# PE filler matmuls in steps without dense work, and an earlier place for the variance step in the Pool loop

A Trainium2 kernel in raw Bass, reviewed for correctness before it was run.

## The reference

~~~python
import numpy as np
import jax
import jax.numpy as jnp
def _softmax(x, axis=-1):
    return jax.nn.softmax(x, axis=axis)
def _gelu(x):
    return jax.nn.gelu(x, approximate=True)
def _silu(x):
    return jax.nn.silu(x)
def _sigmoid(x):
    return jax.nn.sigmoid(x)
def _layernorm(x, axis=-1, eps=1e-05):
    m = jnp.mean(x, axis=axis, keepdims=True)
    v = jnp.var(x, axis=axis, keepdims=True)
    return (x - m) / jnp.sqrt(v + eps)
def _scatter_add(tgt, idx, src, axis=0):
    return tgt.at[idx].add(src)
def _segment_sum(src, seg, n):
    return jax.ops.segment_sum(src, seg, n)
kernel_name = 'mk_seq_postln_d1_jaxref_r8_22b81a'
def setup_inputs(seed: int=0):
    np.random.seed(seed)
    _w = jnp.asarray
    def _L0_attn_setup():
        import jax, jax.numpy as jnp
        import numpy as np
        DIM = 512
        N_HEADS = 32
        N_KV_HEADS = 8
        HEAD_DIM = DIM // N_HEADS
        N_REP = N_HEADS // N_KV_HEADS
        ROPE_BASE = 500000.0
        B, S = (2, 256)
        def _rope_cos_sin(seq_len, head_dim):
            inv_freq = 1.0 / ROPE_BASE ** (jnp.arange(0, head_dim, 2, dtype=jnp.float32) / head_dim)
            t = jnp.arange(seq_len, dtype=jnp.float32)
            freqs = jnp.outer(t, inv_freq)
            return (jnp.cos(freqs), jnp.sin(freqs))
        def _apply_rope(x, cos, sin):
            half = x.shape[-1] // 2
            x1, x2 = (x[..., :half], x[..., half:])
            return jnp.concatenate([x1 * cos - x2 * sin, x2 * cos + x1 * sin], axis=-1)
        key = jax.random.key(seed)
        k1, k2, k3 = jax.random.split(key, 3)
        x = jax.random.normal(k1, (B, S, DIM), dtype=jnp.float32)
        qkv_out = (N_HEADS + 2 * N_KV_HEADS) * HEAD_DIM
        w_qkv = jax.random.normal(k2, (qkv_out, DIM), dtype=jnp.float32) * DIM ** (-0.5)
        w_o = jax.random.normal(k3, (DIM, DIM), dtype=jnp.float32) * DIM ** (-0.5)
        return {'x': x, 'w_qkv': w_qkv, 'w_o': w_o}
    _L0_attn_in = _L0_attn_setup()
    def _L0_ffn_setup():
        import jax, jax.numpy as jnp
        import numpy as np
        B, S, D, O, E, R = (4, 256, 512, 512, 8, 16)
        SCALING = 32.0 / 16.0
        MAX_THRESHOLD = 0.125
        key = jax.random.key(seed)
        ks = jax.random.split(key, 8)
        return {'x': jax.random.normal(ks[0], (B, S, D), jnp.float32), 'W_base': jax.random.normal(ks[1], (O, D), jnp.float32) * (1.0 / np.sqrt(D)), 'b_base': jax.random.normal(ks[2], (O,), jnp.float32) * 0.02, 'W_gate': jax.random.normal(ks[3], (E, D), jnp.float32) * (1.0 / np.sqrt(D)), 'W_thr': jax.random.normal(ks[4], (D,), jnp.float32) * (1.0 / np.sqrt(D)), 'b_thr': jax.random.normal(ks[5], (1,), jnp.float32) * 0.02, 'A_w': jax.random.normal(ks[6], (E, R, D), jnp.float32) * (1.0 / np.sqrt(D)), 'B_w': jax.random.normal(ks[7], (E, O, R), jnp.float32) * (1.0 / np.sqrt(R))}
    _L0_ffn_in = _L0_ffn_setup()
    _d = {'L0_attn_x': _L0_attn_in['x'], 'L0_attn_w_qkv': _L0_attn_in['w_qkv'], 'L0_attn_w_o': _L0_attn_in['w_o'], 'L0_ffn_W_base': _L0_ffn_in['W_base'], 'L0_ffn_b_base': _L0_ffn_in['b_base'], 'L0_ffn_W_gate': _L0_ffn_in['W_gate'], 'L0_ffn_W_thr': _L0_ffn_in['W_thr'], 'L0_ffn_b_thr': _L0_ffn_in['b_thr'], 'L0_ffn_A_w': _L0_ffn_in['A_w'], 'L0_ffn_B_w': _L0_ffn_in['B_w']}
    _x0 = _d['L0_attn_x']
    _d['L0_attn_x'] = jax.random.normal(jax.random.fold_in(jax.random.key(seed), 1), (4, 256, 512), dtype=_x0.dtype)
    del _x0
    return _d
def reference(L0_attn_x, L0_attn_w_qkv, L0_attn_w_o, L0_ffn_W_base, L0_ffn_b_base, L0_ffn_W_gate, L0_ffn_W_thr, L0_ffn_b_thr, L0_ffn_A_w, L0_ffn_B_w):
    def _L0_attn_ref(x, w_qkv, w_o):
        import jax, jax.numpy as jnp
        import numpy as np
        DIM = 512
        N_HEADS = 32
        N_KV_HEADS = 8
        HEAD_DIM = DIM // N_HEADS
        N_REP = N_HEADS // N_KV_HEADS
        ROPE_BASE = 500000.0
        B, S = (2, 256)
        def _rope_cos_sin(seq_len, head_dim):
            inv_freq = 1.0 / ROPE_BASE ** (jnp.arange(0, head_dim, 2, dtype=jnp.float32) / head_dim)
            t = jnp.arange(seq_len, dtype=jnp.float32)
            freqs = jnp.outer(t, inv_freq)
            return (jnp.cos(freqs), jnp.sin(freqs))
        def _apply_rope(x, cos, sin):
            half = x.shape[-1] // 2
            x1, x2 = (x[..., :half], x[..., half:])
            return jnp.concatenate([x1 * cos - x2 * sin, x2 * cos + x1 * sin], axis=-1)
        batch, seq_len, _ = x.shape
        qkv = jnp.einsum('bsd,od->bso', x, w_qkv)
        q_size = N_HEADS * HEAD_DIM
        kv_size = N_KV_HEADS * HEAD_DIM
        q = qkv[:, :, :q_size].reshape(batch, seq_len, N_HEADS, HEAD_DIM).transpose(0, 2, 1, 3)
        k = qkv[:, :, q_size:q_size + kv_size].reshape(batch, seq_len, N_KV_HEADS, HEAD_DIM).transpose(0, 2, 1, 3)
        v = qkv[:, :, q_size + kv_size:].reshape(batch, seq_len, N_KV_HEADS, HEAD_DIM).transpose(0, 2, 1, 3)
        cos, sin = _rope_cos_sin(seq_len, HEAD_DIM)
        cos = cos[None, None]
        sin = sin[None, None]
        q = _apply_rope(q, cos, sin)
        k = _apply_rope(k, cos, sin)
        k = jnp.repeat(k, N_REP, axis=1)
        v = jnp.repeat(v, N_REP, axis=1)
        scale = 1.0 / np.sqrt(HEAD_DIM).astype(np.float32)
        scores = jnp.einsum('bhqd,bhkd->bhqk', q, k) * scale
        causal = jnp.tril(jnp.ones((seq_len, seq_len), dtype=bool))
        scores = jnp.where(causal, scores, jnp.finfo(scores.dtype).min)
        attn = jax.nn.softmax(scores, axis=-1)
        out = jnp.einsum('bhqk,bhkd->bhqd', attn, v)
        out = out.transpose(0, 2, 1, 3).reshape(batch, seq_len, N_HEADS * HEAD_DIM)
        return jnp.einsum('bso,do->bsd', out, w_o)
    def _L0_ffn_ref(x, W_base, b_base, W_gate, W_thr, b_thr, A_w, B_w):
        import jax, jax.numpy as jnp
        import numpy as np
        B, S, D, O, E, R = (4, 256, 512, 512, 8, 16)
        SCALING = 32.0 / 16.0
        MAX_THRESHOLD = 0.125
        base = jnp.einsum('bsd,od->bso', x, W_base) + b_base
        xf = x.reshape(-1, D)
        gate = jax.nn.softmax(xf @ W_gate.T, axis=-1)
        thr = jax.nn.sigmoid(xf @ W_thr + b_thr[0]) * MAX_THRESHOLD
        adapted = gate - thr[:, None]
        selected = (adapted >= 0).astype(x.dtype)
        w = adapted * selected
        wsum = jnp.sum(w, axis=-1, keepdims=True)
        wsum = jnp.where(wsum == 0, jnp.ones_like(wsum), wsum)
        w = w / wsum
        h = jnp.einsum('nd,erd->ner', xf, A_w)
        moe = jnp.einsum('ner,ne,eor->no', h, w, B_w) * SCALING
        return base + moe.reshape(base.shape)
    x = L0_attn_x
    x = _layernorm(x + _L0_attn_ref(x, L0_attn_w_qkv, L0_attn_w_o), axis=-1)
    x = _layernorm(x + _L0_ffn_ref(x, L0_ffn_W_base, L0_ffn_b_base, L0_ffn_W_gate, L0_ffn_W_thr, L0_ffn_b_thr, L0_ffn_A_w, L0_ffn_B_w), axis=-1)
    return x
_drawn_inputs = setup_inputs
def setup_inputs(seed=0):
    import zlib
    import numpy as np
    out = dict(_drawn_inputs(seed))
    spreads = {}
    factors = {'L0_ffn_b_base': 5.53}
    for name, (base, spread) in spreads.items():
        noise = np.random.default_rng([zlib.crc32(name.encode()), seed]).standard_normal(out[name].shape)
        drawn = base * np.exp(spread * noise) if base else spread * noise
        out[name] = jnp.asarray(drawn.astype(out[name].dtype))
    for name, factor in factors.items():
        out[name] = (out[name] * factor).astype(out[name].dtype)
    return out
~~~

## The kernel before

This version passed the check below.

Parts that the change does not touch are left out, as marked.

~~~python
from contextlib import ExitStack
import math
import concourse.bass as bass
from concourse import mybir
F32 = mybir.dt.float32
F32R = mybir.dt.float32r
BF16 = mybir.dt.bfloat16
F16 = mybir.dt.float16
ALU = mybir.AluOpType
ACT = mybir.ActivationFunctionType
AX = mybir.AxisListType
P = 128
B, S, D = 4, 256, 512
NT = S // P
KC = D // P
G, R, DH = 8, 4, 16
H = G * R
QK = (R + 1) * P
QKV = QK + G * DH
E, LR = 8, 16
AG = E * LR + E + 2
EPS = 1e-5
SCALING = 2.0
MAX_THRESHOLD = 0.125
SCALE = 1.0 / math.sqrt(DH)
LIFT = math.log(1024.0) / SCALE
Q_PARTS = (0, 1, 0, 1, 2, 0)
K_PARTS = (0, 0, 1, 1, 0, 2)
ROWS = 16 * len(Q_PARTS)
VC = 3 * DH + 1
UNITS = B * G
PCOLS = R * S + R * P
MASKED = -1e37
WARM_UP = 56
PROBS = 3
V_RING = 3
LAG_ST, LAG_SPLIT, LAG_PV, LAG_GATHER = 6, 7, 8, 8
STEPS = UNITS + 2 * G + 2
def build(nc, xT, x, wqkv, wo, wb, ag, bw, bbase, bthr, tab, out):
    ctx = ExitStack()
    with ctx:
        def sb(name, shape, dt):
            return ctx.enter_context(nc.sbuf_tensor(name, shape, dt))
        def sem(name):
            return ctx.enter_context(nc.semaphore(name))
        raw = sb("raw", [P, 3 * QKV], F32)
        s_buf, y_buf = (raw[:, i * NT * D:(i + 1) * NT * D].rearrange("p (t d) -> p t d", t=NT) for i in range(2))
        wq_hi, wq_lo = (sb(n, [P, KC, QKV], F32R) for n in ("wq_hi", "wq_lo"))
        wo_hi, wo_lo = (sb(n, [P, KC, D], F32R) for n in ("wo_hi", "wo_lo"))
        wb_hi, wb_lo = (sb(n, [P, KC, D], F32R) for n in ("wb_hi", "wb_lo"))
        ag_hi, ag_lo = (sb(n, [P, KC, AG], F32R) for n in ("ag_hi", "ag_lo"))
        bw_hi, bw_lo = (sb(n, [P, D], F32R) for n in ("bw_hi", "bw_lo"))
        xT_raw = sb("xT_raw", [P, KC, S], F32)
        xT_hi, xT_lo = (sb(n, [P, KC, S], F32R) for n in ("xT_hi", "xT_lo"))
        x_tok = sb("x_tok", [P, NT, D], F32)
        swapped = sb("swapped", [P, 2 * S], F32)
        roped_cos = sb("roped_cos", [P, 2 * S], F32)
        qk = sb("qk", [P, R + 1, S], F32)
        part = [sb(f"part{i}", [P, R + 1, S], BF16) for i in range(3)]
        q_aug = [sb(f"q_aug{i}", [ROWS + 2, H, S], BF16) for i in range(2)]
        k_aug = [sb(f"k_aug{i}", [ROWS + 2, G, S], BF16) for i in range(2)]
        v_aug = sb("v_aug", [P, V_RING, NT, G, VC], BF16)
        v_rest = sb("v_rest", [P, NT, G, DH], F32)
        neg_max = sb("neg_max", [P, 2, NT, 4 * R], F32)
        m_part = [sb(f"m_part{i}", [NT * 4 * R, P], BF16) for i in range(2)]
        prob = sb("prob", [P, PROBS, PCOLS], F32)
        p1 = sb("p1", [P, 2, PCOLS], F16)
        p2 = sb("p2", [P, 2, PCOLS], F16)
        o_sum = sb("o_sum", [P, 2, NT * R, DH], F32)
        o_inv = sb("o_inv", [P, 2, NT * R], F32)
        attn = sb("attn", [P, NT, D], F32)
        aT_hi, aT_lo = (sb(n, [P, NT, KC, P], F32R) for n in ("aT_hi", "aT_lo"))
        stats = sb("stats", [P, NT, 6], F32)
        mean_var = sb("mean_var", [P, NT, 2], F32)
        var_eps = sb("var_eps", [P, NT], F32)
        rstd = sb("rstd", [P, NT], F32)
        shift = sb("shift", [P, NT], F32)
        h_raw = sb("h_raw", [P, NT, AG], F32)
        neg_top = sb("neg_top", [P, NT], F32)
        gate_e = sb("gate_e", [P, NT, E], F32)
        gate_c = sb("gate_c", [P, 2, NT], F32)
        gate_r = sb("gate_r", [P, 2, NT], F32)
        gate_t = sb("gate_t", [P, NT], F32)
        gate_w = sb("gate_w", [P, NT, E], F32)
        w_sum = sb("w_sum", [P, NT], F32)
        w_inv = sb("w_inv", [P, NT], F32)
        h_w = sb("h_w", [P, NT, E * LR], F32)
        hT_hi, hT_lo = (sb(n, [P, NT, P], F32R) for n in ("hT_hi", "hT_lo"))
        ident = sb("ident", [P, P], F32)
        ident_b = sb("ident_b", [P, P], BF16)
        mask_b = sb("mask_b", [P, P], BF16)
        b_row = sb("b_row", [P, D], F32)
        b_thr = sb("b_thr", [P, 1], F32)
        tables = sb("tables", [P, 2, S], F32)
        half = sb("half", [P, NT], F32)
        score = [ctx.enter_context(nc.psum_tensor(f"score{i}", [P, 512], F32)) for i in range(2)]
        st_a = ctx.enter_context(nc.psum_tensor("st_a", [P, 1024], F32))
        st_b = ctx.enter_context(nc.psum_tensor("st_b", [P, 512], F32))
        o_ps = ctx.enter_context(nc.psum_tensor("o_ps", [P, 512], F32))
        acc = ctx.enter_context(nc.psum_tensor("acc", [P, 512], F32))
        turn_ps = ctx.enter_context(nc.psum_tensor("turn", [P, 512], F32))
        o_view = o_ps[:, 0:NT * R * VC].rearrange("p (n c) -> p n c", c=VC)
        raw_in = [sem(f"raw_in{i}") for i in range(4)]
        raw_hi = sem("raw_hi")
        raw_lo = sem("raw_lo")
        xT_in, x_in, small_in = sem("xT_in"), sem("x_in"), sem("small_in")
        xT_hi_done, xT_lo_done = sem("xT_hi_done"), sem("xT_lo_done")
        consts, ones = sem("consts"), sem("ones")
        acc_full, acc_free = sem("acc_full"), sem("acc_free")
        turn_full, turn_free = sem("turn_full"), sem("turn_free")
        swap_done, rope_done, rest_done = sem("swap_done"), sem("rope_done"), sem("rest_done")
        v_step = sem("v_step")
        part_done = [sem(f"part_done{i}") for i in range(3)]
        aug_in = [sem(f"aug_in{i}") for i in range(2)]
        max_in = [sem(f"max_in{i}") for i in range(2)]
        score_full, score_free = sem("score_full"), sem("score_free")
        st_full, exp_done, masked, p1_done = sem("st_full"), sem("exp_done"), sem("masked"), sem("p1_done")
        p2_dve, p2_pool = sem("p2_dve"), sem("p2_pool")
        pv_done, o_evac, o_scaled = sem("pv_done"), sem("o_evac"), sem("o_scaled")
        turn_hi = sem("turn_hi")
        stat_done, rstd_done, ln_done, yb_done = sem("stat_done"), sem("rstd_done"), sem("ln_done"), sem("yb_done")
# ... lines 122 to 124 left out
        ACC, TURN = ("qkv", "wo", "adapt", "ffn"), ("max", "attnT", "yT", "hT")
        def qkv_steps(b):
            return {1: (-1, 1, 2), 2: (5, 7, 9), 3: (14, 15, 16)}[b]
        def tasks(j):
            todo = []
            for b in range(B):
# ... lines 131 to 142 left out
                }.get(j, [])
            if j % 4 == 0 and 0 < j <= UNITS:
                todo.insert(0, ("max", (j - 1) // G, (j // 4 - 1) % 2))
            return todo
        def turns(j, late):
            now = [t for t in tasks(j) if t[0] in TURN]
            return [t for t in now if (t[0] + str(t[2]) in ("attnT0", "yT1", "hT1")) == late]
        def dense_of(j):
            return [t for t in tasks(j) if t[0] in ACC]
        prologue = [("qkv", 0, i) for i in range(3)]
        order = prologue + [t for j in range(-1, STEPS) for t in dense_of(j)]
        order += [t for j in range(STEPS) for late in (False, True) for t in turns(j, late)]
        def nth(task, kinds):
            return sum(t[0] in kinds for t in order[:order.index(task)])
# ... lines 157 to 168 left out
        def bank(task):
            return {("qkv", 0, 1): st_b, ("qkv", 0, 2): o_ps}.get(task, acc)
        block = ctx.enter_context(nc.Block())
        @block.sync
        def _(sp):
# ... lines 174 to 209 left out
            for j in range(STEPS):
# ... lines 211 to 223 left out
                for b in range(1, B):
                    if j == (G * (b - 1) + 5 if b > 1 else qkv_steps(b)[2] + 2):
                        fill_aug(b)
                for kind, b, t in dense_of(j - 1):
                    if kind == "ffn":
                        sp.wait_ge(ln_done, 4 * b + 2 + t + 1)
# ... lines 230 to 233 left out
        def _(pe):
# ... lines 235 to 242 left out
            def dense_quarter(task, q):
# ... lines 244 to 279 left out
                else:
# ... lines 281 to 287 left out
                    if kind == "ffn" and q == KC - 1:
                        pe.wait_ge(turn_free, nth(("hT", b, t), TURN) + 1)
                        last = three(acc[:, :], hT_hi[:, t, :], hT_lo[:, t, :], bw_hi[:, :], bw_lo[:, :], False, True)
                if q == 3:
                    last.then_inc(acc_full, 1)
            def scores(u, n):
                b, g = divmod(u, G)
                if g == 0 and n == 0:
                    pe.wait_ge(aug_in[b % 2], 16 * 12 * (b // 2 + 1))
                    if b == 0:
                        pe.wait_ge(consts, 3)
                q, k = q_aug[b % 2], k_aug[b % 2]
                t, heads = ((0, (0, 1, 2, 3)), (1, (0, 1)), (1, (2, 3)))[n]
                use = 3 * u + n
                if use >= 2:
                    pe.wait_ge(score_free, use - 1)
                width = (t + 1) * P
                for i, r in enumerate(heads):
                    pe.matmul(score[use % 2][:, i * width:(i + 1) * width],
                              q[0:ROWS, R * g + r, t * P:(t + 1) * P], k[0:ROWS, g, 0:width],
                              start=True, stop=False)
                    last = pe.matmul(score[use % 2][:, (i + 1) * width - P:(i + 1) * width],
                                     ident_b[:, :], mask_b[:, :], start=False, stop=True)
                last.then_inc(score_full, 1)
            def scores_t(u, late):
                b, g = divmod(u, G)
                if g % 4 == 0 and not late:
                    n = 2 * b + g // 4
                    pe.wait_ge(max_in[n % 2], 64 * (n // 2 + 1))
                if u == 0:
                    pe.wait_ge(ones, 2)
                if u:
                    pe.wait_ge(exp_done, 2 * u if late else 2 * u - 1)
                q, k = q_aug[b % 2], k_aug[b % 2]
                if late:
                    last = pe.matmul(st_b[:, :], k[:, g, P:S], q[:, R * g:R * g + R, P:S], start=True, stop=True)
                else:
                    for i in range(2):
                        last = pe.matmul(st_a[:, i * 512:(i + 1) * 512], k[:, g, 0:P],
                                         q[:, R * g + 2 * i:R * g + 2 * i + 2, :], start=True, stop=True)
                last.then_inc(st_full, 1)
            def values(u):
                b, g = divmod(u, G)
                i = u % 2
                pe.wait_ge(p1_done, u + 1)
                pe.wait_ge(p2_dve, u + 1)
                pe.wait_ge(p2_pool, u + 1)
                if g == 0:
                    pe.wait_ge(v_step, 3 * (b + 1))
                if u == 0:
                    pe.wait_ge(ones, 3)
                if u:
                    pe.wait_ge(o_evac, 2 * u)
                v = [v_aug[:, b % V_RING, t, g, :] for t in range(NT)]
                for t in range(NT):
                    for r in range(R):
                        dst = o_view[:, R * t + r, :]
                        at = [(r * S + t * P, 0)] + ([(R * S + r * P, 1)] if t else [])
                        for c, kb in at:
                            for pp in (p1, p2):
                                last = pe.matmul(dst, pp[:, i, c:c + P], v[kb], start=(kb == 0 and pp is p1),
                                                 stop=((c, kb) == at[-1] and pp is p2))
                last.then_inc(pv_done, 1)
            def max_turn(b, half_):
                take(("max", b, half_), TURN, turn_full, turn_free)
                pe.wait_ge(score_free, 3 * 4 * (2 * b + half_ + 1))
                pe.transpose(turn_ps[0:NT * 4 * R, 0:P], neg_max[:, half_, :, :].rearrange("p t h -> p (t h)"),
                             ident[:, :]).then_inc(turn_full, 1)
            def turn_rows(task, src, ready, count):
                take(task, TURN, turn_full, turn_free)
                pe.wait_ge(ready, count)
                for k in range(KC):
                    last = pe.transpose(turn_ps[:, k * P:(k + 1) * P], src[:, k * P:(k + 1) * P], ident[:, :])
                last.then_inc(turn_full, 1)
            def turn(task):
                kind, b, t = task
                if kind == "max":
                    max_turn(b, t)
                if kind == "attnT":
                    turn_rows(task, attn[:, t, :], o_scaled, G * (b + 1))
                if kind == "yT":
                    turn_rows(task, y_buf[:, t, :], ln_done, 4 * b + t + 1)
                if kind == "hT":
                    take(task, TURN, turn_full, turn_free)
                    pe.wait_ge(hw_done, b + 1)
                    pe.transpose(turn_ps[:, 0:P], h_w[:, t, :], ident[:, :]).then_inc(turn_full, 1)
            def dense(j, q):
                for task in tasks(j):
                    if task[0] in ACC:
                        dense_quarter(task, q)
            pe.wait_ge(consts, 2)
            for _ in range(WARM_UP):
                pe.matmul(score[0][:, 0:P], ident_b[:, :], ident_b[:, :], start=True, stop=True)
            for i in range(3):
                for q in range(4):
                    dense_quarter(("qkv", 0, i), q)
            for q in range(4):
                dense(-1, q)
            for j in range(STEPS):
                first, second, third = j < UNITS, 0 <= j - LAG_ST < UNITS, 0 <= j - LAG_PV < UNITS
                if second:
                    scores_t(j - LAG_ST, False)
                    scores_t(j - LAG_ST, True)
                if first:
                    scores(j, 0)
                if first:
                    scores(j, 1)
                if third:
                    values(j - LAG_PV)
                for task in turns(j, False):
                    turn(task)
                dense(j, 0)
                dense(j, 1)
                if first:
                    scores(j, 2)
                dense(j, 2)
                dense(j, 3)
                for task in turns(j, True):
                    turn(task)
        @block.scalar
        def _(act):
            def high(n):
                act.wait_ge(raw_in[slot(n)], arrived(n))
                _, cols, hi, _, scale = chunks[n]
                act.activation(hi, raw_slot[slot(n)][:, 0:cols], ACT.Copy, scale=scale).then_inc(raw_hi, 1)
            def x_high(b):
                act.wait_ge(xT_in, 16 * (b + 1))
                if b:
                    act.wait_ge(acc_full, nth(("qkv", b - 1, 2), ACC) + 1)
                act.activation(xT_hi[:, :, :], xT_raw[:, :, :], ACT.Copy).then_inc(xT_hi_done, 1)
            def qkv(b, i):
                acc = bank(("qkv", b, i))
                act.wait_ge(acc_full, nth(("qkv", b, i), ACC) + 1)
                n = 3 * b + i
                if n:
                    act.wait_ge(rope_done, n)
                w = 2 * S if i < 2 else S
                act.activation(swapped[0:64, 0:w], acc[64:128, 0:w], ACT.Copy).then_inc(swap_done, 1)
                act.activation(swapped[64:128, 0:w], acc[0:64, 0:w], ACT.Copy).then_inc(swap_done, 1)
                if i == 2:
                    if b >= V_RING:
                        act.wait_ge(pv_done, G * (b - V_RING + 1))
                    v = v_aug[:, b % V_RING, :, :, :]
                    src = acc[:, S:2 * S].rearrange("p (t g d) -> p t g d", t=NT, g=G)
                    act.activation(v[:, :, :, 0:DH], src, ACT.Copy).then_inc(v_step, 1)
            def v_second(b):
                act.wait_ge(acc_free, nth(("qkv", b, 2), ACC) + 1)
                act.activation(v_aug[:, b % V_RING, :, :, DH:2 * DH], v_rest[:, :, :, :], ACT.Copy).then_inc(v_step, 1)
            def exps(u, late):
                i = u % PROBS
                if not late:
                    if u >= PROBS:
                        act.wait_ge(p2_dve, u - PROBS + 1)
                        act.wait_ge(p2_pool, u - PROBS + 1)
                    act.wait_ge(st_full, 2 * u + 1)
                    act.activation(prob[:, i, 0:R * S], st_a[:, :], ACT.Exp, scale=SCALE).then_inc(exp_done, 1)
                else:
                    act.wait_ge(st_full, 2 * u + 2)
                    act.activation(prob[:, i, R * S:PCOLS], st_b[:, :], ACT.Exp, scale=SCALE).then_inc(exp_done, 1)
            def first_part(u):
                i = u % 2
                act.wait_ge(masked, 2 * u + 2)
                if u >= 2:
                    act.wait_ge(pv_done, u - 1)
                act.activation(p1[:, i, :], prob[:, u % PROBS, :], ACT.Copy).then_inc(p1_done, 1)
            def turned(task):
                kind, b, t = task
                act.wait_ge(turn_full, nth(task, TURN) + 1)
                if kind == "attnT" and b:
                    act.wait_ge(acc_full, nth(("ffn", b - 1, t), ACC) + 1)
                if kind == "yT":
                    act.wait_ge(acc_full, nth(("wo", b, t), ACC) + 1)
                act.activation(aT_hi[:, t, :, :].rearrange("p k q -> p (k q)"), turn_ps[:, :], ACT.Copy).then_inc(turn_hi, 1)
            def h_turned(task):
                kind, b, t = task
                act.wait_ge(turn_full, nth(task, TURN) + 1)
                if b:
                    act.wait_ge(acc_full, nth(("ffn", b - 1, t), ACC) + 1)
                act.activation(hT_hi[:, t, :], turn_ps[:, 0:P], ACT.Copy).then_inc(turn_hi, 1)
            def adapt(task):
                kind, b, t = task
                act.wait_ge(acc_full, nth(task, ACC) + 1)
                if b:
                    act.wait_ge(hw_done, b)
                act.activation(h_raw[:, :, :], acc[:, :].rearrange("p (t n) -> p t n", t=NT)[:, :, 0:AG],
                               ACT.Copy).then_inc(acc_free, 1)
            def normalize(n, src, dst, t):
                act.wait_ge(rstd_done, n + 1)
                act.activation(dst, src, ACT.Identity, bias=shift[:, t:t + 1],
                               scale=rstd[:, t:t + 1]).then_inc(ln_done, 1)
            def turn(task):
                if task[0] in ("attnT", "yT"):
                    turned(task)
                if task[0] == "hT":
                    h_turned(task)
            def gate(b):
                act.wait_ge(gate_dve, b + 1)
                if b == 0:
                    act.wait_ge(consts, 4)
                for t in range(NT):
                    act.activation(gate_e[:, t, :], h_raw[:, t, E * LR:E * LR + E], ACT.Exp, bias=neg_top[:, t:t + 1],
                                   accum_out=gate_c[:, 0, t:t + 1]).then_inc(gate_act, 1)
                act.activation(gate_c[:, 1, :], h_raw[:, :, AG - 2], ACT.Exp, scale=-1.0,
                               bias=b_thr[:, 0:1]).then_inc(gate_act, 1)
            def tiles_of(i):
# ... lines 493 to 501 left out
            def split_probabilities(j):
                if 0 <= j - LAG_SPLIT < UNITS:
                    first_part(j - LAG_SPLIT)
            x_high(0)
# ... lines 506 to 518 left out
            for j in range(STEPS):
                before = dense_of(j - 1)
                for task in turns(j - 1, True):
                    turn(task)
                if j < UNITS:
                    split_probabilities(j)
                for kind, b, t in before:
                    if kind == "qkv":
                        qkv(b, t)
                    if kind == "adapt":
                        adapt((kind, b, t))
                if 0 <= j - LAG_ST < UNITS:
                    exps(j - LAG_ST, False)
                if 0 <= j - LAG_ST < UNITS:
                    exps(j - LAG_ST, True)
                if j >= UNITS:
                    split_probabilities(j)
                for task in turns(j, False):
                    turn(task)
                for kind, b, t in dense_of(j - 2):
                    if kind == "qkv":
                        split_first(b, t)
                for kind, b, t in before:
# ... lines 542 to 547 left out
                    if kind == "qkv" and t == 2:
                        v_second(b)
                for kind, b, t in dense_of(j - 2):
                    if kind == "qkv":
                        split_second(b, t)
# ... lines 553 to 559 left out
        def _(dve):
# ... lines 561 to 594 left out
            def maximum(u, i):
# ... lines 596 to 603 left out
                dve.tensor_reduce(neg_max[:, n % 2, t, at:at + heads],
                                  score[use % 2][:, :].rearrange("p (h k) -> p h k", h=heads), AX.X, ALU.max,
                                  negate=True).then_inc(score_free, 1)
            def max_parts(b, half_):
                n = 2 * b + half_
# ... lines 609 to 658 left out
            def gate_top(b):
                dve.wait_ge(acc_free, nth(("adapt", b, 0), ACC) + 1)
                dve.tensor_reduce(neg_top[:, :], h_raw[:, :, E * LR:E * LR + E], AX.X, ALU.max,
                                  negate=True).then_inc(gate_dve, 1)
            def gate_one(b):
                dve.wait_ge(gate_act, 3 * (b + 1))
# ... lines 665 to 708 left out
            for i in range(2):
                dve.memset(k_aug[i][ROWS:ROWS + 2, :, :], 1.0).then_inc(ones, 1)
            dve.memset(v_aug[:, :, :, :, 3 * DH:VC], 1.0).then_inc(ones, 1)
            x_low(0)
            for n in range(KC):
# ... lines 714 to 719 left out
            for j in range(STEPS):
                first = j < UNITS
                gates = [b for kind, b, t in dense_of(j - 1) if kind == "adapt"]
                for task in dense_of(j - 1):
                    if task[0] in ("wo", "ffn"):
                        statistics(task)
                for task in turns(j - 1, True):
                    turn(task)
                if first:
                    maximum(j, 0)
                for kind, b, t in dense_of(j - 1):
                    if kind == "qkv":
                        qkv(b, t)
                for b in gates:
                    gate_top(b)
                if 0 <= j - LAG_SPLIT < UNITS:
                    second_part(j - LAG_SPLIT)
                if first:
# ... lines 738 to 740 left out
                for b in gates:
                    gate_one(b)
                    gate_inverse(b)
                if 0 <= j - LAG_GATHER < UNITS:
                    gather(j - LAG_GATHER)
                for b in gates:
# ... lines 747 to 752 left out
                    gate_weights(b)
                for n in chunk_step:
                    if chunk_step[n] == j:
                        low(n)
                for b in range(2, B):
                    if j == qkv_steps(b)[0] - 1:
                        x_low(b)
        @block.gpsimd
        def _(pool):
            links = [0]
            def link(ins):
                links[0] += 1
                ins.then_inc(pool_chain, 1)
                pool.wait_ge(pool_chain, links[0])
            link(pool.memset(ident[:, :], 1.0))
            link(pool.memset(mask_b[:, :], 0.0))
            link(pool.memset(ident_b[:, :], 1.0))
            diagonal = dict(compare_op=ALU.is_equal, fill=0.0, base=0, pattern=[[-1, P]], channel_multiplier=1)
            pool.affine_select(out=ident[:, :], in_=ident[:, :], **diagonal).then_inc(consts, 1)
            pool.affine_select(out=ident_b[:, :], in_=ident_b[:, :], **diagonal).then_inc(consts, 1)
            pool.affine_select(out=mask_b[:, :], in_=mask_b[:, :], compare_op=ALU.is_ge, fill=MASKED, base=0,
                               pattern=[[-1, P]], channel_multiplier=1).then_inc(consts, 1)
            pool.memset(half[:, :], -0.5)
            pool.wait_ge(small_in, 48)
            pool.tensor_scalar(b_thr[:, :], b_thr[:, :], -1.0, 0.0, ALU.mult, ALU.add).then_inc(consts, 1)
            def qkv(b, i):
                n = 3 * b + i
                tiles = 2 if i < 2 else 1
                w = tiles * S
                pool.wait_ge(swap_done, 2 * n + 2)
                sin = tables[:, 1:2, :].broadcast_to([P, tiles, S])
                swap = swapped[:, 0:w].rearrange("p (i t) -> p i t", i=tiles)
                link(pool.tensor_tensor(swap, swap, sin, ALU.mult))
                pool.wait_ge(acc_free, nth(("qkv", b, i), ACC) + 1)
                if i == 0:
                    pool.wait_ge(part_done[2], 3 * b)
                pool.tensor_tensor(qk[:, 2 * i:2 * i + tiles, :].rearrange("p i t -> p (i t)"), roped_cos[:, 0:w],
                                   swapped[:, 0:w], ALU.add).then_inc(rope_done, 1)
            def v_third(b):
                pool.wait_ge(v_step, 3 * b + 2)
                pool.tensor_tensor(v_aug[:, b % V_RING, :, :, 2 * DH:3 * DH], v_rest[:, :, :, :],
                                   v_aug[:, b % V_RING, :, :, DH:2 * DH], ALU.subtract).then_inc(v_step, 1)
            def split_first(b, i):
                c = slice(2 * i, min(2 * i + 2, R + 1))
                pool.wait_ge(part_done[0], 3 * b + i + 1)
                pool.tensor_tensor(qk[:, c, :], qk[:, c, :], part[0][:, c, :], ALU.subtract).then_inc(rest_done, 1)
            def split_second(b, i):
                c = slice(2 * i, min(2 * i + 2, R + 1))
                pool.wait_ge(part_done[1], 3 * b + i + 1)
                pool.wait_ge(rest_done, 3 * b + i + 1)
                pool.tensor_tensor(part[2][:, c, :], qk[:, c, :], part[1][:, c, :], ALU.subtract).then_inc(part_done[2], 1)
            def mask(u):
                i = u % PROBS
                for c, width in ((0, S), (R * S, P)):
                    pool.wait_ge(exp_done, 2 * u + (2 if c else 1))
                    v = prob[:, i, c:c + R * width].rearrange("p (r q) -> p r q", r=R)[:, :, 0:P]
                    pool.affine_select(out=v, in_=v, compare_op=ALU.is_ge, fill=0.0, base=0,
                                       pattern=[[0, R], [1, P]], channel_multiplier=-1).then_inc(masked, 1)
            def second_part(u):
                i = u % 2
                c = slice(R * S, PCOLS)
                pool.wait_ge(p1_done, u + 1)
                pool.tensor_tensor(p2[:, i, c], prob[:, u % PROBS, c], p1[:, i, c], ALU.subtract).then_inc(p2_pool, 1)
            def scale(u):
                b, g = divmod(u, G)
                i = u % 2
                pool.wait_ge(o_evac, 2 * u + 2)
                if b and g == 0:
                    pool.wait_ge(turn_full, nth(("attnT", b - 1, NT - 1), TURN) + 1)
                dst = attn[:, :, g * R * DH:(g + 1) * R * DH].rearrange("p t (r d) -> p t r d", r=R)
                src = o_sum[:, i, :, :].rearrange("p (t r) d -> p t r d", t=NT)
                inv = o_inv[:, i, :].rearrange("p (t r) -> p t r", t=NT).unsqueeze(3).broadcast_to([P, NT, R, DH])
                pool.tensor_tensor(dst, src, inv, ALU.mult).then_inc(o_scaled, 1)
            def inverse_deviation(n, t):
                pool.wait_ge(stat_done, n + 1)
                link(pool.tensor_scalar(var_eps[:, t:t + 1], mean_var[:, t, 1:2], EPS, 0.0, ALU.add, ALU.add))
                link(pool.tensor_tensor(rstd[:, t:t + 1], var_eps[:, t:t + 1], half[:, t:t + 1], ALU.pow))
                pool.tensor_scalar(shift[:, t:t + 1], mean_var[:, t, 0:1], rstd[:, t:t + 1], -1.0, ALU.mult,
                                   ALU.mult).then_inc(rstd_done, 1)
            for i in range(3):
                split_second(0, i)
            v_third(0)
            for j in range(STEPS):
                if j < UNITS and 0 <= j - LAG_SPLIT:
                    second_part(j - LAG_SPLIT)
                if 0 <= j - LAG_ST < UNITS:
                    mask(j - LAG_ST)
                for kind, b, t in dense_of(j - 1):
                    if kind in ("wo", "ffn"):
                        inverse_deviation(4 * b + t + (2 if kind == "ffn" else 0), t)
                if j >= UNITS and j - LAG_SPLIT < UNITS:
                    second_part(j - LAG_SPLIT)
                for kind, b, t in dense_of(j - 2):
                    if kind == "wo":
                        pool.wait_ge(ln_done, 4 * b + t + 1)
                        pool.tensor_tensor(s_buf[:, t, :], y_buf[:, t, :], b_row[:, :], ALU.add).then_inc(yb_done, 1)
                for kind, b, t in dense_of(j - 2):
                    if kind == "qkv":
                        split_first(b, t)
                for kind, b, t in dense_of(j - 1):
                    if kind == "qkv":
                        qkv(b, t)
                if 0 <= j - LAG_GATHER < UNITS:
                    scale(j - LAG_GATHER)
                for kind, b, t in dense_of(j - 2):
                    if kind == "qkv":
                        split_second(b, t)
                        if t == 2:
                            v_third(b)
def kernel(L0_attn_x, L0_attn_w_qkv, L0_attn_w_o, L0_ffn_W_base, L0_ffn_b_base, L0_ffn_W_gate, L0_ffn_W_thr,
           L0_ffn_b_thr, L0_ffn_A_w, L0_ffn_B_w):
    import numpy as np
    import concourse.bacc as bacc
    from concourse.bass_utils import run_bass_kernel_spmd
    x = np.asarray(L0_attn_x)
    half_, freq, group = np.meshgrid(np.arange(2), np.arange(DH // 2), np.arange(G), indexing="ij")
    within = half_ * (DH // 2) + freq
    cols = [((R * group + r) * DH + within).ravel() for r in range(R)]
    cols += [(H * DH + group * DH + within).ravel(), np.arange(H * DH + G * DH, H * DH + 2 * G * DH)]
    cols = np.concatenate(cols)
    def chunked(w):
        return np.ascontiguousarray(w.T.reshape(KC, P, w.shape[0]).transpose(1, 0, 2))
    a_w = np.asarray(L0_ffn_A_w).reshape(E * LR, D)
    adapter = np.concatenate([a_w, np.asarray(L0_ffn_W_gate), np.asarray(L0_ffn_W_thr)[None],
                              np.zeros((1, D), np.float32)])
    inv_freq = (1.0 / 500000.0 ** (np.arange(0, DH, 2, dtype=np.float32) / np.float32(DH))).astype(np.float32)
    angle = np.outer(np.arange(S, dtype=np.float32), inv_freq).astype(np.float32)
    cos, sin = np.cos(angle), np.sin(angle)
    f = freq.ravel()
    sign = np.where(half_.ravel() == 0, -1.0, 1.0).astype(np.float32)
    tab = np.stack([cos[:, f].T, sin[:, f].T * sign[:, None]], axis=1).astype(np.float32)
    arrays = {
        "xT": np.ascontiguousarray(x.reshape(B, S, KC, P).transpose(0, 3, 2, 1)),
        "x": np.ascontiguousarray(x),
        "wqkv": chunked(np.asarray(L0_attn_w_qkv)[cols]),
        "wo": chunked(np.asarray(L0_attn_w_o)),
        "wb": chunked(np.asarray(L0_ffn_W_base)),
        "ag": chunked(adapter).reshape(P, KC * AG),
        "bw": np.ascontiguousarray(np.asarray(L0_ffn_B_w).transpose(0, 2, 1).reshape(E * LR, D)),
        "bbase": np.ascontiguousarray(np.broadcast_to(np.asarray(L0_ffn_b_base), (P, D))),
        "bthr": np.ascontiguousarray(np.broadcast_to(np.asarray(L0_ffn_b_thr), (P, 1))),
        "tab": np.ascontiguousarray(tab),
    }
    nc = bacc.Bacc("TRN2", target_bir_lowering=False, num_devices=1)
    aps = {n: nc.dram_tensor(f"in_{n}", a.shape, mybir.dt.from_np(a.dtype), kind="ExternalInput").ap()
           for n, a in arrays.items()}
    out = nc.dram_tensor("out", (B, S, D), F32, kind="ExternalOutput").ap()
    by_row = "b (t p) d -> b p t d"
    build(nc, aps["xT"], aps["x"].rearrange(by_row, p=P), aps["wqkv"], aps["wo"], aps["wb"], aps["ag"], aps["bw"],
          aps["bbase"], aps["bthr"], aps["tab"], out.rearrange(by_row, p=P))
    r = run_bass_kernel_spmd(nc, [{f"in_{n}": a for n, a in arrays.items()}], core_ids=[0])
    return r.results[0]["out"]
~~~

## The change

The change keeps the TensorEngine busy in pipeline steps that hold no dense projection, so that its clock does not fall back between bursts. `keep_warm(KEEP)` issues 40 small identity matmuls into the 120 columns of the `o_ps` bank that `o_view` does not use, so no result is touched and no semaphore is needed. On Pool, `inverse_deviation` moves ahead of `mask`, so the layer-norm scale is ready sooner and does not sit behind a wait for the step's exponentials.

~~~diff
--- before.py
+++ after.py
@@ -32,8 +32,9 @@
 PCOLS = R * S + R * P
 MASKED = -1e37
 WARM_UP = 56
 PROBS = 3
+KEEP = 40
 V_RING = 3
 LAG_ST, LAG_SPLIT, LAG_PV, LAG_GATHER = 6, 7, 8, 8
 STEPS = UNITS + 2 * G + 2
 def build(nc, xT, x, wqkv, wo, wb, ag, bw, bbase, bthr, tab, out):
@@ -370,8 +371,11 @@
                 if kind == "hT":
                     take(task, TURN, turn_full, turn_free)
                     pe.wait_ge(hw_done, b + 1)
                     pe.transpose(turn_ps[:, 0:P], h_w[:, t, :], ident[:, :]).then_inc(turn_full, 1)
+            def keep_warm(n):
+                for _ in range(n):
+                    pe.matmul(o_ps[:, NT * R * VC:512], ident_b[:, :], ident_b[:, 0:512 - NT * R * VC], start=True, stop=True)
             def dense(j, q):
                 for task in tasks(j):
                     if task[0] in ACC:
                         dense_quarter(task, q)
@@ -403,8 +407,10 @@
                 dense(j, 2)
                 dense(j, 3)
                 for task in turns(j, True):
                     turn(task)
+                if not dense_of(j):
+                    keep_warm(KEEP)
         @block.scalar
         def _(act):
             def high(n):
                 act.wait_ge(raw_in[slot(n)], arrived(n))
@@ -834,13 +840,13 @@
             v_third(0)
             for j in range(STEPS):
                 if j < UNITS and 0 <= j - LAG_SPLIT:
                     second_part(j - LAG_SPLIT)
-                if 0 <= j - LAG_ST < UNITS:
-                    mask(j - LAG_ST)
                 for kind, b, t in dense_of(j - 1):
                     if kind in ("wo", "ffn"):
                         inverse_deviation(4 * b + t + (2 if kind == "ffn" else 0), t)
+                if 0 <= j - LAG_ST < UNITS:
+                    mask(j - LAG_ST)
                 if j >= UNITS and j - LAG_SPLIT < UNITS:
                     second_part(j - LAG_SPLIT)
                 for kind, b, t in dense_of(j - 2):
                     if kind == "wo":
~~~

## The check

The check is the build for the chip, then a run in the instruction-level simulator with its race detector on. The run must end, and the outputs must be finite and agree with the reference within bounds. The ways it can end:

A. it passes
B. a data race: two accesses to the same memory (SBUF, PSUM or DRAM) that nothing orders, a PSUM bank conflict among them
C. a semaphore race: a wait that different increments can meet, or an increment or clear that is not ordered with a wait and can change what the wait sees
D. deadlock or hang: instructions wait on each other for ever, whether the build finds the cycle, the simulator stops, or the run times out
E. NaN or inf turns up in an output or on the way
F. wrong values: finite, but they differ from the reference by more than the check allows
G. a read of memory that was never written or still holds another tile's data, or an access out of bounds
H. the build refuses the kernel: no space, an operand or instruction that the hardware rules do not allow, or a check of the builder such as low-precision accumulation
I. the chip stops the program with an error

## The review, before the run

**Shape and operands of the filler.** `NT * R * VC` is 2·4·49 = 392, so the output is `o_ps[:, 392:512]`, 120 fp32 columns inside one bank. The moving operand `ident_b[:, 0:120]` matches. `ident_b` is finished, because PE waits `consts` ≥ 2 before the warm-up. Safe.

**Accumulation bits.** `start=True` clears the written-bits of the whole bank in all four quadrants. Every group in `values(u)` opens and closes before `keep_warm` on the same in-order queue, and each later group opens with its own start. No partial sum is lost, and the data in columns 0:392 stays. Safe.

**Prologue use of `o_ps`.** `bank` gives `o_ps` to `("qkv", 0, 2)`, whose V half covers columns 256:512. The first possible filler is in step 0, behind `scores(0, 0)` and its `aug_in` wait. Those copies need all the split parts, hence `rope_done`. For batch 0, DVE raises it in `rotate(i)`, after the reads of its own `qkv(0, i)`. `v_second` uses `acc_free` as proof that `v_rest` is written. The old reads should be over.

**`o_ps` between PE and the evacuation.** In the old code this bank was handed over exclusively. PE signals `pv_done`, `gather(u)` on DVE reads and raises `o_evac` twice, and the next `values` waits `pe.wait_ge(o_evac, 2 * u)`. The filler is outside that handshake.

Step 8 shows it. The visible qkv steps are -1, 1, 2, 5, 7, 9, 14, 15 and 16. `wo` for batch 0 cannot run before all eight of its units are gathered, at step 15. `dense_of(8)` is therefore empty and the filler runs.

PE issues `values(0)`, the `max` turn, `scores(8, 2)`, then 40 matmuls into `o_ps`. The last relevant wait is `score_free` ≥ 25, met by DVE's `maximum(8, 0)`, which precedes `gather(0)` in DVE order. The `max` turn needs only `score_free` ≥ 24. PE first waits for `o_evac` ≥ 2 in `values(1)`, in step 9. So `gather(0)` may read `o_view` while the filler writes the same bank.

The times overlap too. At 120 columns each, forty matmuls take about 2 µs warm and 4 µs cold, and the gather needs only `pv_done` and a few DVE instructions before it. Steps 10 to 13 repeat the pattern.

The columns are disjoint (0:392 against 392:512), so at byte level nothing overlaps. That does not help. The Trainium skill's page "PSUM — Partial Sum Buffer" says a TensorE write and a VectorE access to the same bank and quadrant collide even at different columns, and that the guard must be by bank. All 128 partitions are touched, so all four quadrants are shared. All eight banks are allocated, so no idle bank was available.

**Pool reorder.** `inverse_deviation` in step j waits for `stat_done` from DVE's first work of step j. That work needs `acc_full` from PE's step j-1. That step depends on masks from earlier steps: `first_part(j - LAG_SPLIT)` needs the mask of step j-1 at the latest. Nothing upstream needs the mask of step j, so there is no cycle. `rstd` and `shift` are still reused only after the yT and `ln_done` chain, which does not pass through the mask. Safe.

**Semaphore counts.** `keep_warm` increments nothing and waits on nothing. The reorder changes no totals for `masked`, `rstd_done` or `pool_chain`. Safe.

**Numerics and reads.** The filler columns are not read after the prologue, and identity products are finite.

**Least trusted place.** `keep_warm` writing `o_ps` with no wait on `o_evac`. The remaining doubt is whether the race detector tracks PSUM by bank or only by bytes.

A 0.25, B 0.69, C 0.01, D 0.02, E 0.005, F 0.01, G 0.005, H 0.01, I 0.00.

Forecast: B

## The result

The version failed with a data race.

~~~text
PsumBankConflict: PSUM bank conflict (core 0): DVE READ(o_ps) and the earlier PE WRITE(o_ps) both use PSUM bank 5, partitions 0-31, and nothing orders them: the earlier instruction is PE instruction #651 and engine DVE is only synchronized with PE instructions through #607. Two engines may not access one 2048-byte PSUM bank within the same 32-partition quadrant at the same time, reads included and whether or not their bytes overlap (here partitions 0-127 on PE and 0-127 on DVE): the bank is one single-ported RAM per partition and the hardware does not arbitrate. On trn2 the NEFF runs to completion and NRT reports TRAINIUM_NC_ERROR_TYPE_PSUM_COLLISION (NRT_EXEC_COMPLETED_WITH_ERR, code 1004), a colliding read can return corrupted data and a colliding Activation or DVE write is mostly dropped; measured for every pairing of a PE write, an Activation read or write and a DVE read or write in one block, clean across quadrants and across banks. Order the two with a semaphore wait, or put them on different banks. (neuron-cc's scheduler fences such pairs, in a pass concourse does not run; Tile serializes the accesses to each PSUM bank.)
Prior Instruction I-928 :  PE Matmult out=[dt.float32@o_ps_set+392:[[512, 128], [1, 120]]] in=[dt.bfloat16@ident_b_set:[[128, 128], [1, 120]], dt.bfloat16@ident_b_set:[[128, 128], [1, 128]]] start_tensor_calc=True stop_tensor_calc=True tile_size=(128, 128) tile_position=(0, 0) 
Current Instruction I-4428 : DVE TensorReduce wait:S[pv_done]>=1 out=[dt.float32@o_sum_set:[[256, 128], [1, 128]]] in=[dt.float32@o_ps_set:[[512, 128], [49, 8], [1, 16], [16, 3]]] op=AluOpType.add axis=AxisListType.X  update:S[o_evac]++1
~~~

## The repair

A later version passed the same check. Against the failing version:

~~~diff
--- before.py
+++ after.py
@@ -366,21 +366,22 @@
                     max_turn(b, t)
                 if kind == "attnT":
                     turn_rows(task, attn[:, t, :], o_scaled, G * (b + 1))
                 if kind == "yT":
                     turn_rows(task, y_buf[:, t, :], ln_done, 4 * b + t + 1)
                 if kind == "hT":
                     take(task, TURN, turn_full, turn_free)
                     pe.wait_ge(hw_done, b + 1)
                     pe.transpose(turn_ps[:, 0:P], h_w[:, t, :], ident[:, :]).then_inc(turn_full, 1)
-            def keep_warm(n):
-                for _ in range(n):
-                    pe.matmul(o_ps[:, NT * R * VC:512], ident_b[:, :], ident_b[:, 0:512 - NT * R * VC], start=True, stop=True)
+            def keep_warm(j):
+                pe.wait_ge(acc_free, sum(t[0] in ACC for i in range(-1, j) for t in tasks(i)) + 3)
+                for _ in range(KEEP):
+                    pe.matmul(acc[:, 0:P], ident_b[:, :], ident_b[:, :], start=True, stop=True)
             def dense(j, q):
                 for task in tasks(j):
                     if task[0] in ACC:
                         dense_quarter(task, q)
             pe.wait_ge(consts, 2)
             for _ in range(WARM_UP):
                 pe.matmul(score[0][:, 0:P], ident_b[:, :], ident_b[:, :], start=True, stop=True)
             for i in range(3):
                 for q in range(4):
@@ -400,22 +401,22 @@
                     values(j - LAG_PV)
                 for task in turns(j, False):
                     turn(task)
                 dense(j, 0)
                 dense(j, 1)
                 if first:
                     scores(j, 2)
                 dense(j, 2)
                 dense(j, 3)
+                if j >= G and not dense_of(j):
+                    keep_warm(j)
                 for task in turns(j, True):
                     turn(task)
-                if not dense_of(j):
-                    keep_warm(KEEP)
         @block.scalar
         def _(act):
             def high(n):
                 act.wait_ge(raw_in[slot(n)], arrived(n))
                 _, cols, hi, _, scale = chunks[n]
                 act.activation(hi, raw_slot[slot(n)][:, 0:cols], ACT.Copy, scale=scale).then_inc(raw_hi, 1)
             def x_high(b):
                 act.wait_ge(xT_in, 16 * (b + 1))
                 if b:
~~~

## Which parts matter

Each of these was run through the same check:

- only the part of the repair at lines 375 to 377 (from `def keep_warm(n):`) of the failing version: deadlocked ("DeadlockException: Deadlock detected! / simulate(): machine quiescent with 46 timeline(s) still parked — deadlock: /   core 0 I-3786: parked on SemWait { wait: SyncWait { sync_type: semaphore, id: 113, ant_name: Some("acc_full"), wait_mode: sem_ge_imm, wait_value: Some(5), wait_reg: None }, receive_overhead_ns: 4 }")
- only the part of the repair at lines 409 to 412 (from `for task in turns(j, True):`) of the failing version: failed with a data race, as before

## Why

The fault is `keep_warm` and its call `if not dense_of(j): keep_warm(KEEP)`. The fillers write `o_ps[:, NT * R * VC:512]`, which is columns 392 to 511. The printed reduction of `gather` reads within columns 0 to 391 of the same bank. The bytes are disjoint, but the bank and all four partition quadrants are shared, and no semaphore stands between the two.

The tool's instruction is the first reduction of `gather(0)`. It waits `S[pv_done]>=1`, reads `o_ps` as 8 groups of stride 49, and raises `o_evac`. With `LAG_GATHER` = 8 it belongs to step 8.

On PE, step 8 ends in this order: `values(0)`, the `max` transpose, the four matmuls of `scores(8, 2)`, then 40 fillers. The wait on `score_free` in `scores(8, 2)` is met by a reduction that DVE performs before the gather. PE's next wait on `o_evac` is in `values(1)`, in step 9. The fillers are therefore free to run while `gather(0)` reads.

The tool's numbers agree. DVE is synchronized through PE #607 and the writer is #651, a gap of 44. That is 4 score matmuls plus 40 fillers if #607 is the `max` transpose. If #607 is instead the last matmul of `values(0)`, #651 is the 39th filler. The message does not say which, or whether separate waits are numbered, but both readings lie in step 8.

The repair moves the filler to `acc[:, 0:P]`, behind a wait on `acc_free` for the three prologue tasks and every dense task of earlier steps. From the visible qkv steps that is 3 + 5 = 8 at step 8. The filler runs only when `dense_of(j)` is empty, so every earlier use of `acc` has been released. The next readers wait on `acc_full` of a later task, which PE issues after the fillers. The write is now ordered on both sides, so this is a cure and does not merely silence the check.

The runs of parts show that the two hunks go together:

- **New body, old call.** The call passes `KEEP`, so `j` becomes 40. The first filler, at the end of step 0, waits for `acc_free` over the prologue and all dense tasks of steps -1 to 39. In PE's code order `qkv(1, 1)` comes after that wait, in step 1. PE has then issued four dense tasks, three in the prologue and one in step -1. The printed waiter wants `acc_full` ≥ 5, the completion of the fifth, and its reader stands in step 2 of its own loop. So the reader waits for PE, and PE waits for releases of tasks it has not yet issued. The message prints only this one of 46 parked timelines; PE's own wait is inferred from the code.
- **New call, old body.** The call passes `j` as the count, so step 8 still puts eight fillers into `o_ps`, and the race remains.

The body is thus the cure, and the changed argument is needed for its wait count to be right. No run separates `j >= G` or the place before the late turns from the changed argument, so it is not settled whether either is needed. The moved `mask` call on Pool has nothing to do with the fault: it is unchanged in the version that passed.

## On a chip

Yes, whenever the two accesses overlap in time. The tool message and the Trainium skill's page "PSUM — Partial Sum Buffer" both say that a PE write and a DVE read of one bank and quadrant collide even at different columns: the run ends with code 1004, and the read can return wrong data, here the attention sums. No run on a chip is shown, so how often they would overlap is not known.

## The review in hindsight

The review named the fault and the letter. The deciding step was to place the filler outside the `pv_done` and `o_evac` handshake: "PE first waits for `o_evac` ≥ 2 in `values(1)`, in step 9." It also checked that `score_free` ≥ 25 gives no order, because `maximum(8, 0)` precedes `gather(0)` on DVE. The tool reported exactly `gather(0)` against a filler.

Two places were softer than the rest. "The old reads should be over" closed the prologue's use of `o_ps` by a chain that runs partly through lines left out. The run reached step 8 without a report there, so it did no harm. "Steps 10 to 13 repeat the pattern" rests on the visible qkv steps and on the argument that no `wo` task comes before step 15; it was not seen, because the run stopped before those steps.

The 0.25 kept for a pass came from doubt whether the detector works by bank or by bytes. The message settles this: it tracks the bank and quadrant.

## What to carry to other kernels

When dummy or filler work writes PSUM, unused columns of a live bank are not free space. The filler needs the same handshake as the bank's real writer, or a bank whose earlier readers are known to have finished and whose later ones wait for it. Check too that no accumulation group is open in the bank, because a start clears its written-bits. List every engine that touches the bank and find the wait that orders the filler against each, before it and after it. When a helper's parameter changes meaning, change its callers with it: here the new body with the old call deadlocked.
